# A change to a kernel

A Trainium2 kernel in raw Bass. Each change is traced through the code before it is run; then its result is given, and at the end why.

## The inputs

From the reference program:

~~~python
kernel_name = 'mk_adaln_d1_jaxref_r8_9aa6c8'
~~~

The reference program's inputs, by name, type and shape:

~~~text
L0_attn_u: float32 [4, 512, 256]
L0_attn_W_in: float32 [4640, 256]
L0_attn_conv_w: float32 [4352, 1, 4]
L0_attn_conv_b: float32 [4352]
L0_attn_z_bias: float32 [256]
L0_attn_D: float32 [32]
L0_attn_W_out: float32 [256, 256]
L0_ffn_W1: float32 [1024, 256]
L0_ffn_W2: float32 [256, 1024]
L0_ffn_W3: float32 [1024, 256]
L0_c: float32 [4, 256]
L0_wmod: float32 [256, 1536]
~~~

## The kernel

This version passes the check below. Parts that the changes do not touch are left out, as marked.

~~~python
from contextlib import ExitStack
import concourse.bass as bass
from concourse import mybir
F32 = mybir.dt.float32
F32R = mybir.dt.float32r
BF16 = mybir.dt.bfloat16
ALU = mybir.AluOpType
ACT = mybir.ActivationFunctionType
P = 128
B, L, D = 4, 512, 256
NH, HD, NS = 32, 8, 64
HID = 1024
TAPS = 4
KT = D // P
CH = L // P
TT = B * CH
JH = 4
NG = NH // JH
GT = 4
GC = JH * HD
NM = HID // P
# ... lines 22 to 31 stand in the diff
        def sem(name):
            return ctx.enter_context(nc.semaphore(name))
        ps = ctx.enter_context(nc.psum_tensor("ps", [P, 8, BANK], F32))
        ht_hi = sb("ht_hi", [P, KT, B * L], F32R)
        ht_lo = sb("ht_lo", [P, KT, B * L], F32R)
        x_tok = sb("x_tok", [P, TT, D], F32)
        cst = sb("cst", [P, 5, P], F32)
        ident, triu, strict, ones, hadamard = (cst[:, i, :] for i in range(5))
# ... lines 40 to 43 left out
        zb_sb = sb("zb_sb", [P, 2], F32)
        gates = sb("gates", [P, B, 2, D], F32)
        shift = sb("shift", [P, 2, KT, B], F32)
        scale1 = sb("scale1", [P, 2, KT, B], F32)
        stats = sb("stats", [P, CH, 6], F32)
        meanvar = sb("meanvar", [P, CH, 2], F32)
# ... lines 50 to 56 stand in the diff
        u_sb = sb("u_sb", [P, TT, D], F32, reg_a)
        xn = sb("xn", [P, 2, CH, D], F32, reg_a)
        wx_raw = sb("wx_raw", [P, 2, KT, P], F32, reg_a)
        wx_hi = sb("wx_hi", [P, 2, KT, P], F32R, reg_a)
        wx_lo = sb("wx_lo", [P, 2, KT, P], F32R, reg_a)
        h32 = sb("h32", [P, KT, L], F32, reg_a)
# ... lines 63 to 65 left out
        w2_hi = sb("w2_hi", [P, NM, D], F32R)
        w2_lo = sb("w2_lo", [P, NM, D], F32R)
        reg_b = ExitStack()
        c_sb = sb("c_sb", [P, KT, B], F32, reg_b)
        c_exp = sb("c_exp", [P, KT, B], F32, reg_b)
        c_silu = sb("c_silu", [P, KT, B], F32, reg_b)
# ... lines 72 to 80 stand in the diff
        wg_hi = sb("wg_hi", [P, GT, KT, P], F32R, reg_b)
        wg_lo = sb("wg_lo", [P, GT, KT, P], F32R, reg_b)
        cw_act = sb("cw_act", [P, GT, 2], F32, reg_b)
        cw_dve = sb("cw_dve", [P, GT, 3], F32, reg_b)
        p_slot = sb("p_slot", [P, TT, JH], F32, reg_b)
        acc = sb("acc", [P, 2, GT, L], F32, reg_b)
        decay = sb("decay", [P, JH, L], F32, reg_b)
        reg_c = ExitStack()
# ... lines 89 to 95 stand in the diff
        sp_a = sb("sp_a", [P, B, CH, NH], F32, reg_c)
        reg_c.close()
        mix = sb("mix", [P, JH, L], F32, reg_b)
        b_tok = sb("b_tok", [P, 2, 3 * P], F32, reg_b)
        yt_sb = sb("yt_sb", [2 * GC, L], F32, reg_b)
        xds = sb("xds", [P, 2, NV, GC], F32, reg_b)
        st_sb = sb("st_sb", [P, 2, 3, GC], F32, reg_b)
        xs = sb("xs", [P, 2, JH * (P + HD)], F32, reg_b)
        y_off = sb("y_off", [P, 3, GC], F32, reg_b)
        reg_b.close()
        hid_hi = sb("hid_hi", [P, NM, L], F32R)
        yv = sb("yv", [P, CH, D], F32)
        u2 = sb("u2", [P, CH, D], F32)
        sz = sb("sz", [P, KT, L], F32)
        gy = sb("gy", [P, KT, L], F32)
        hid_lo = sb("hid_lo", [P, NM, L], F32R)
        hid = sb("hid", [P, 2, L], F32)
        silu_sb = sb("silu_sb", [P, 2, L], F32)
        xn2 = sb("xn2", [P, CH, D], F32)
        h32b = sb("h32b", [P, KT, L], F32)
        h2_hi = sb("h2_hi", [P, KT, L], F32R)
        h2_lo = sb("h2_lo", [P, KT, L], F32R)
# ... lines 118 to 130 stand in the diff
        up_mm silu_done hid_done hhi2 hlo2 down_mm out_mul x2_done
        """.split()
        s = {n: sem(n) for n in names}
        block = ctx.enter_context(nc.Block())
        @block.sync
        def _(sp):
            def load(dst, src, name):
                sp.dma_start(dst, src).then_inc(s[name], 16)
            u_b = u.rearrange("(b c p) d -> b p c d", b=B, p=P)
            out_b = out.rearrange("(b c p) d -> b p c d", b=B, p=P)
            load(c_sb[:], c_t, "ld_c")
            load(u_sb[:, 0:CH, :], u_b[0], "ld_u0")
            load(cst[:], consts, "ld_cst")
            load(wmod_sb[:, :, 0:2 * D], wmod[:, :, 0:2 * D], "ld_wmod")
            load(wx_raw[:], w_x, "ld_wx")
            load(wa_raw[:], w_a, "ld_wa")
            load(conv_sb[:], conv, "ld_conv")
            for b in range(1, B):
# ... lines 149 to 165 stand in the diff
                if b:
                    sp.wait_ge(s["x1_done"], 2 * b)
                load(u2[:], u_b[b], "ld_res")
            for b in range(B):
                sp.wait_ge(s["x2_done"], SLOTS + CH * (b + 1))
                sp.dma_start(out_b[b], x_tok[:, b * CH:(b + 1) * CH, :]).then_inc(s["st_out"], 16)
            sp.wait_ge(s["st_out"], 16 * B)
        @block.tensor
        def _(pe):
            mm = nc.tensor.matmul
            def split_mm(o, w_hi, w_lo, x_hi, x_lo, first, last):
                mm(o, w_hi, x_hi, start=first, stop=False)
                mm(o, w_hi, x_lo, start=False, stop=False)
                return mm(o, w_lo, x_hi, start=False, stop=last)
            def modulation(kinds, bank):
                pe.wait_ge(s["c_silu_done"], 1)
                for k, kind in enumerate(kinds):
                    for m in range(KT):
                        o = ps[:, bank, (2 * k + m) * B:(2 * k + m + 1) * B]
                        for kt in range(KT):
                            i = mm(o, wmod_sb[:, kt, kind * D + m * P:kind * D + (m + 1) * P], c_silu[:, kt, :],
                                   start=(kt == 0), stop=(kt == KT - 1))
                i.then_inc(s["mod_mm"], 1)
            def norm_transposes(b):
# ... lines 190 to 192 left out
                for c in range(CH):
                    for kt in range(KT):
                        i = nc.tensor.transpose(ps[:, 2 + kt, c * P:(c + 1) * P],
                                                xn[:, b % 2, c, kt * P:(kt + 1) * P], ident)
                i.then_inc(s["lnT_mm"], 1)
            def gate_rows(b):
                if b < 2:
                    pe.wait_ge(s["h32_done"], KT * B)
                else:
                    pe.wait_ge(s["gate_ev"], b - 1)
# ... lines 203 to 206 left out
                i.then_inc(s["gate_mm"], 1)
# ... lines 208 to 237 left out
            pe.wait_ge(s["ld_cst"], 16)
            norm_transposes(0)
            pe.wait_ge(s["ld_wmod"], 16)
            modulation((0, 1), 0)
            pe.wait_ge(s["mod_ev"], 2)
# ... lines 243 to 251 left out
            pe.wait_ge(s["ld_wmod2"], 16)
            modulation((3, 4), 7)
            pe.wait_ge(s["c_rows_done"], KT * B)
# ... lines 255 to 258 left out
            pe.wait_ge(s["mod_ev"], 4)
            mm(ps[:, 7, :], triu, sp_a[:].rearrange("p b c h -> p (b c h)"), start=True,
               stop=True).then_inc(s["ptok_mm"], 1)
            pe.wait_ge(s["xtok_ev"], 2 * B)
            for c in range(CH - 1):
                for t in range(CH - 1 - c):
                    v = V0[c] + t
                    o = ps[:, 4 + v // 3, (v % 3) * B * NH:(v % 3 + 1) * B * NH]
                    i = mm(o, strict, sp_a[:, :, c, :], start=True, stop=(t == 0))
                    for k in range(t):
                        i = mm(o, ones, sp_a[:, :, c + 1 + k, :], start=False, stop=(k == t - 1))
# ... lines 270 to 283 stand in the diff
            def b_transposes(q, b, p, first):
                pe.wait_ge(s["taps"], 12 * q + 3 * (p + 1))
                if not first or p:
                    pe.wait_ge(s["bt_ev"], 2 * q + p)
                for c in range(CH - 1):
# ... lines 289 to 299 stand in the diff
                    pe.wait_ge(s["mixed"], 4 * q + 2 * p)
                for c in range(CH):
                    for a in range(2):
                        i = mm(ps[:, 2 + a, c * P:(c + 1) * P],
                               acc[NS * a:NS * (a + 1), b % 2, p, c * P:(c + 1) * P],
                               acc[NS * a:NS * (a + 1), b % 2, 2 + p, c * P:(c + 1) * P],
                               start=True, stop=True)
                        if c == CH - 1:
                            i.then_inc(s["score"], 1)
            def states(q, b):
                pe.wait_ge(s["bt_ev"], 2 * q + 2)
                pe.wait_ge(s["xds_done"], 3 * q + 3)
                for p in range(2):
                    for c in range(CH - 1):
                        n = CH - 1 - c
                        o = ps[:, 6, 3 * P + p * 48 + c * 16:3 * P + (p + 1) * 48]
                        i = mm(o, b_tok[:, p, c * P:(c + 1) * P],
                               xds[:, b % 2, V0[c]:V0[c] + n, 16 * p:16 * (p + 1)],
                               start=(c == 0), stop=(c == CH - 2))
                i.then_inc(s["state"], 1)
            def inter(q, b, first):
                pe.wait_ge(s["st_copy"], 2 * q + 2)
# ... lines 322 to 324 left out
                for c in range(1, CH):
                    for p in range(2):
                        i = mm(ps[GC:2 * GC, 7, c * P:(c + 1) * P], st_sb[:, p, c - 1, :],
                               acc[:, b % 2, 2 + p, c * P:(c + 1) * P], start=(p == 0), stop=(p == 1))
                i.then_inc(s["inter"], 1)
            def intra(q, b):
                pe.wait_ge(s["xs_done"], q + 1)
                pe.wait_ge(s["mixed"], 4 * q + 4)
# ... lines 333 to 338 left out
            def y_transposes(q):
                pe.wait_ge(s["yt_ev"], 2 * q + 2)
                pe.sem_inc(s["pe_waits"], 1)
# ... lines 342 to 346 left out
            def w2_transform(n):
                if n < 2:
                    pe.wait_ge(s["taps"], NG * B * GT * 3)
                else:
                    pe.wait_ge(s["mixed"], NG * B * JH)
                mm(ps[:, n, :], hadamard, stage[:, NM * D + n * BANK:NM * D + (n + 1) * BANK], start=True,
                   stop=True).then_inc(s["w2_mm"], 1)
            def z_project(b, zt):
                if not isinstance(b, int):
# ... lines 356 to 360 left out
                for kt in range(KT):
                    x0 = ht_hi[:, kt, bass.ds(b * L, L)]
                    x1 = ht_lo[:, kt, bass.ds(b * L, L)]
                    i = split_mm(ps[:, zt, :], wz_hi[:, zt, kt, :], wz_lo[:, zt, kt, :], x0, x1, kt == 0, kt == KT - 1)
                i.then_inc(s["z_mm"], 1)
            def step(g, b, gq=None, gr=None):
                bq, br = (b - 1) % B, (b - 2) % B
                q = gq * B + bq if gq is not None else None
                r = gr * B + br if gr is not None else None
                first = r is None
                project = g is not None
                if not project:
                    pe.wait_ge(s["bfly"], 6)
# ... lines 374 to 381 stand in the diff
                    w2_transform(0)
# ... lines 383 to 390 stand in the diff
                    proj(g, b, 1)
                else:
                    w2_transform(1)
                if r is not None:
                    y_transposes(r)
                if q is not None:
                    scores(q, bq, 1, first)
                if project:
                    proj(g, b, 2)
                else:
                    z_project(0, 0)
                if q is not None:
                    states(q, bq)
                if project:
                    proj(g, b, 3)
                else:
# ... lines 407 to 433 stand in the diff
                for b in range(B):
                    step(g, b, gq=(g - 1 if b == 0 else g), gr=(g - 1 if b < 2 else g))
            step(None, 0, gq=NG - 1, gr=NG - 1)
            intra(NG * B - 1, B - 1)
            def yT_transposes(b, bank):
                if isinstance(b, int):
                    src = x_tok[:, b * CH:(b + 1) * CH, :]
                    pe.wait_ge(s["y_done"], (NG - 1) * B + b + 1)
# ... lines 442 to 445 left out
                for kt in range(KT):
                    for c in range(CH):
                        i = nc.tensor.transpose(ps[:, bank + kt, c * P:(c + 1) * P], src[:, c, kt * P:(kt + 1) * P], ident)
                    i.then_inc(s["yT_mm"], 1)
            def out_project(b, bank):
                pe.wait_ge(s["gated"], KT * (b + 1))
                for c in range(CH):
                    for kt in range(KT):
                        i = mm(ps[:, bank + c // 2, (c % 2) * D:(c % 2 + 1) * D], gy[:, kt, c * P:(c + 1) * P],
# ... lines 455 to 457 left out
            def norm2_transposes(b):
                pe.wait_ge(s["xn2_done"], CH * (b + 1))
                for kt in range(KT):
                    for c in range(CH):
                        i = nc.tensor.transpose(ps[:, 6 + kt, c * P:(c + 1) * P], xn2[:, c, kt * P:(kt + 1) * P], ident)
                    i.then_inc(s["lnT2"], 1)
            def up(b, fronts):
# ... lines 465 to 467 left out
                for m in range(NM):
                    if m >= 2:
                        pe.wait_ge(s["hid_done"], b * NM + m - 1)
                    for half in range(2):
                        for kt in range(KT):
                            i = split_mm(ps[:, 2 * half + m % 2, :], w13_hi[:, m, half, kt, :],
# ... lines 474 to 476 left out
            def down(b, c):
# ... lines 478 to 480 left out
                for m in range(NM):
                    i = split_mm(ps[:, 4 + c % 2, 0:D], hid_hi[:, m, c * P:(c + 1) * P], hid_lo[:, m, c * P:(c + 1) * P],
                                 w2_hi[:, m, :], w2_lo[:, m, :], m == 0, m == NM - 1)
                i.then_inc(s["down_mm"], 1)
            def ffn_step(b, normed, ahead):
# ... lines 486 to 491 left out
                down(b, 0)
                if ahead:
                    yT_transposes(b + 2, 2)
                down(b, 1)
                if ahead:
# ... lines 497 to 503 stand in the diff
            y_transposes(NG * B - 1)
            pe.wait_ge(s["ld_wo"], 16)
            out_project(0, 4)
            z_project(1, 0)
            z_project(1, 1)
            pe.wait_ge(s["w2_split"], 4)
            yT_transposes(1, 2)
            pe.wait_ge(s["y_done"], NG * B)
            norm2_transposes(0)
            out_project(1, 2)
            with pe.Fori(0, B - 2) as b:
# ... lines 515 to 518 left out
        def _(act):
            af = nc.scalar.activation
            act.wait_ge(s["ld_c"], 16)
            af(c_exp[:], c_sb[:], ACT.Exp, scale=-1.0).then_inc(s["c_exp_done"], 1)
            def h_parts(b):
                act.wait_ge(s["lnT_mm"], b + 1)
                for kt in range(KT):
# ... lines 526 to 528 left out
                    af(h32[:, kt, :], ps[:, 2 + kt, :], ACT.Identity, bias=shift[:, 0, kt, b:b + 1],
                       scale=scale1[:, 0, kt, b:b + 1]).then_inc(s["h32_done"], 1)
                for kt in range(KT):
                    act.wait_ge(s["h32_done"], KT * b + kt + 1)
                    nc.scalar.copy(ht_hi[:, kt, b * L:(b + 1) * L], h32[:, kt, :]).then_inc(s["hhi_done"], 1)
# ... lines 534 to 540 left out
            def x_evacuate(b):
                for xt in range(2):
                    n = 2 * b + xt
                    act.wait_ge(s["xT_mm"], n + 1)
                    nc.scalar.copy(x_tok[:, b * CH:(b + 1) * CH, xt * P:(xt + 1) * P],
                                   ps[:, 4 + xt, :].rearrange("p (c m) -> p c m", c=CH)).then_inc(s["xtok_ev"], 1)
            act.wait_ge(s["mod_ev"], 2)
            act.wait_ge(s["ld_conv"], 16)
# ... lines 549 to 555 left out
            def gate_size(b):
                act.wait_ge(s["gate_mm"], b + 1)
                af(gates[:, b].rearrange("p k d -> p (k d)"), ps[:, 2 + b % 2, :], ACT.Abs).then_inc(s["gate_abs"], 1)
            act.wait_ge(s["a_mm"], 1)
            af(a_abs[:], ps[:, 6, :], ACT.Abs).then_inc(s["abs_done"], 1)
            act.wait_ge(s["abs_done"], 1)
            af(a_exp[:], a_abs[:], ACT.Exp, scale=-1.0).then_inc(s["aexp_done"], 1)
            act.wait_ge(s["aexp_done"], 1)
            af(a_exp[:], a_exp[:], ACT.Ln, bias=1.0).then_inc(s["aln_done"], 1)
            x_evacuate(B - 1)
            act.wait_ge(s["p_copy"], 1)
            af(e_tok[:].rearrange("p t h -> p (t h)"), ps[:, 7, :], ACT.Exp, scale=-1.0).then_inc(s["e_done"], 1)
            act.wait_ge(s["dk_mm"], 1)
            for k in range(2):
# ... lines 570 to 595 stand in the diff
                af(decay[:, j, :], decay[:, j, :], ACT.Exp, scale=-1.0).then_inc(s["exp_done"], 1)
            def inter_evacuate(r, start):
                act.wait_ge(s["inter"], r + 1)
                if not start:
                    act.wait_ge(s["y_tok"], r)
                nc.scalar.copy(yt_sb[GC:2 * GC, P:], ps[GC:2 * GC, 7, P:]).then_inc(s["yt_ev"], 1)
            def intra_evacuate(r):
                act.wait_ge(s["intra"], r + 1)
                nc.scalar.copy(yt_sb[0:GC, :], ps[0:GC, 7, :]).then_inc(s["yt_ev"], 1)
            def w2_upper(n):
                act.wait_ge(s["w2_mm"], n + 1)
                nc.scalar.copy(w2_hi[:, 2 * n:2 * n + 2, :].rearrange("p m d -> p (m d)"),
                               ps[:, n, :]).then_inc(s["w2_hi_done"], 1)
            def step(g, b, attend=True, project=True, gq=None, gr=None, first=False):
                bq = (b - 1) % B
                q = gq * B + bq if attend else None
                first_r = isinstance(gr, int) and gr == 0 and b == 2
                if project and b == 0:
                    if attend:
                        act.wait_ge(s["tap0"], g * (GT * B))
                    nc.scalar.copy(cw_act[:], conv_sb[:, bass.ds(g * GT, GT), TAPS - 1:TAPS + 1]).then_inc(s["cwa"], 1)
                if project and b == 1:
                    act.wait_ge(s["exp_done"], g * 4 * B) if not (isinstance(g, int) and g == 0) else None
                    nc.scalar.mul(p_slot[:], p_tok[:, :, bass.ds(g * JH, JH)], -1.0).then_inc(s["p_sl"], 1)
                    act.wait_ge(s["p_sl"], g + 1)
                if attend:
                    b_evacuate(q, 0)
                    decays(q, bq, 0, first)
                if gr is not None:
                    inter_evacuate(gr * B + (b - 2) % B, first_r)
                if project:
                    if b == 0:
                        act.wait_ge(s["cwa"], g + 1)
# ... lines 629 to 631 left out
                if attend:
                    decays(q, bq, 1, first)
                if gr is not None:
                    intra_evacuate(gr * B + (b - 2) % B)
                if attend:
                    decays(q, bq, 2, first)
# ... lines 638 to 642 left out
                if attend:
                    decays(q, bq, 3, first)
# ... lines 645 to 647 left out
            act.wait_ge(s["xT_mm"], 2 * B)
            nc.scalar.copy(cw_act[:], conv_sb[:, 0:GT, TAPS - 1:TAPS + 1]).then_inc(s["cwa"], 1)
            act.wait_ge(s["cwa"], 1)
            last_tap(0, 0, 0)
            last_tap(0, 0, 1)
            gate_size(2)
            gate_size(3)
            last_tap(0, 0, 2)
            last_tap(0, 0, 3)
            for b in range(1, B):
                step(0, b, gq=0, gr=(None if b == 1 else 0), first=(b == 1))
            with act.Fori(1, NG) as g:
                for b in range(B):
                    step(g, b, gq=(g - 1 if b == 0 else g), gr=(g - 1 if b < 2 else g))
            step(None, 0, gq=NG - 1, gr=NG - 1, project=False)
            def silu_gate(b):
                for zt in range(2):
                    act.wait_ge(s["z_mm"], 2 * b + zt + 1)
                    if not (isinstance(b, int) and b == 0):
                        act.wait_ge(s["gated"], KT * (b - 1) + zt + 1)
                    af(sz[:, zt, :], ps[:, zt, :], ACT.Silu, bias=zb_sb[:, zt:zt + 1]).then_inc(s["silu_z"], 1)
            def h2_parts(b):
                for kt in range(KT):
                    act.wait_ge(s["lnT2"], KT * b + kt + 1)
                    af(h32b[:, kt, :], ps[:, 6 + kt, :], ACT.Identity, bias=shift[:, 1, kt, bass.ds(b, 1)],
                       scale=scale1[:, 1, kt, bass.ds(b, 1)]).then_inc(s["h32b_done"], 1)
                for kt in range(KT):
                    act.wait_ge(s["h32b_done"], KT * b + kt + 1)
                    nc.scalar.copy(h2_hi[:, kt, :], h32b[:, kt, :]).then_inc(s["h2hi_done"], 1)
            def hidden(b):
                for m in range(NM):
                    n = b * NM + m
                    act.wait_ge(s["up_mm"], n + 1)
                    af(silu_sb[:, m % 2, :], ps[:, m % 2, :], ACT.Silu).then_inc(s["silu_done"], 1)
                    act.wait_ge(s["hid_done"], n + 1)
                    nc.scalar.copy(hid_hi[:, m, :], hid[:, m % 2, :]).then_inc(s["hhi2"], 1)
            act.wait_ge(s["ld_zb"], 16)
            inter_evacuate(NG * B - 1, False)
            silu_gate(0)
            intra_evacuate(NG * B - 1)
# ... lines 688 to 699 left out
        def _(dve):
            ts = nc.vector.tensor_scalar
            tt = nc.vector.tensor_tensor
            stt = nc.vector.scalar_tensor_tensor
            dve.wait_ge(s["c_exp_done"], 1)
            ts(c_exp[:], c_exp[:], 1.0, None, ALU.add).then_inc(s["c_one"], 1)
            dve.wait_ge(s["c_one"], 1)
            nc.vector.reciprocal(c_exp[:], c_exp[:]).then_inc(s["c_rec"], 1)
            dve.wait_ge(s["c_rec"], 1)
            tt(c_silu[:], c_sb[:], c_exp[:], ALU.mult).then_inc(s["c_silu_done"], 1)
            dve.wait_ge(s["c_silu_done"], 1)
            def normalise(src, dst, n, names):
# ... lines 712 to 714 left out
                for c in range(CH):
                    dve.wait_ge(s[st], n * CH + c + 1)
                    dve.sem_inc(s["dve_waits"], 1)
# ... lines 718 to 729 left out
            def taps(a, bank, w, name, n, between=()):
                for k in range(TAPS - 1):
                    d = k + 1
                    if k:
                        dve.wait_ge(s[name], n + k)
                    stt(a[:, d:], ps[:, bank, 0:L - d], w[:, TAPS - 1 - d:TAPS - d], a[:, d:], ALU.mult,
                        ALU.add).then_inc(s[name], 1)
                    if k < len(between):
                        between[k]()
# ... lines 739 to 743 left out
            def modulation(n):
                dve.wait_ge(s["mod_mm"], n + 1)
                mod = ps[:, 7 * n, 0:2 * KT * B].rearrange("p (k m b) -> p k m b", k=2, m=KT)
                nc.vector.tensor_copy(shift[:, n], mod[:, 0]).then_inc(s["mod_ev"], 1)
                ts(scale1[:, n], mod[:, 1], 1.0, None, ALU.add).then_inc(s["mod_ev"], 1)
            def gate_rows(b):
                gp = ps[:, 2 + b % 2, :]
                gt = gates[:, b].rearrange("p k d -> p (k d)")
                sign = xn[:, b % 2, 0:2, :].rearrange("p c d -> p (c d)")
                dve.wait_ge(s["gate_abs"], b + 1)
                if b < 2:
                    dve.wait_ge(s["lnT_mm"], B)
                else:
                    dve.wait_ge(s["gate_ev"], b - 1)
                ts(sign, gp, 0.0, 2.0, ALU.is_ge, ALU.mult).then_inc(s["gate_sign"], 1)
                ts(gt, gt, 0.25, None, ALU.max).then_inc(s["gate_sign"], 1)
                dve.wait_ge(s["gate_sign"], 2 * b + 2)
                stt(gt, sign, -1.0, gt, ALU.add, ALU.mult).then_inc(s["gate_ev"], 1)
            norm1(0)
            dve.wait_ge(s["ld_wx"], 16)
            nc.vector.tensor_copy(wx_hi[:], wx_raw[:]).then_inc(s["wx_split"], 1)
            dve.wait_ge(s["wx_split"], 1)
            tt(wx_lo[:], wx_raw[:], wx_hi[:].bitcast(F32), ALU.subtract).then_inc(s["wx_split"], 1)
            modulation(0)
            dve.wait_ge(s["ld_wa"], 16)
            nc.vector.tensor_copy(wa_hi[:], wa_raw[:]).then_inc(s["wa_split"], 1)
            dve.wait_ge(s["wa_split"], 1)
            tt(wa_lo[:], wa_raw[:], wa_hi[:].bitcast(F32), ALU.subtract).then_inc(s["wa_split"], 1)
            norm1(1)
            for kt in range(KT):
                for b in range(B):
                    nc.vector.tensor_copy(c_rows[:, kt, b, :],
# ... lines 776 to 782 stand in the diff
                dve.wait_ge(s["ld_conv"], 16)
                x_taps(b)
            dve.wait_ge(s["aln_done"], 1)
            stt(sp_a[:].rearrange("p b c h -> p (b c h)"), ps[:, 6, :], 0.0, a_exp[:], ALU.max,
                ALU.add).then_inc(s["sp_done"], 1)
# ... lines 788 to 802 stand in the diff
                dve.wait_ge(s["score"], 4 * q + j + 1)
                dve.wait_ge(s["masked"], 4 * q + j + 1)
                if not first:
                    dve.wait_ge(s["intra"], q)
                tt(mix[:, j, :], ps[:, 2 + j % 2, :], decay[:, j, :], ALU.mult).then_inc(s["mixed"], 1)
# ... lines 808 to 814 stand in the diff
                    src = ps[NS * a:NS * (a + 1), 6, 3 * P:3 * P + 96].rearrange("n (p t w) -> n p t w", p=2, t=3)
                    for p in range(2):
                        k = 2 * HD * p + HD * a
                        i = nc.vector.tensor_copy(st_sb[NS * a:NS * (a + 1), p, :, k:k + HD],
                                                  src[:, p, :, HD * a:HD * (a + 1)])
                    i.then_inc(s["st_copy"], 1)
            def y_combine(gq, q, b):
                x = x_tok[:, b * CH:(b + 1) * CH, bass.ds(gq * GC, GC)]
                x_later = x_tok[:, b * CH + 1:(b + 1) * CH, bass.ds(gq * GC, GC)]
                y = ps[:, 7, 0:2 * P].rearrange("p (c k w) -> p c k w", c=CH, k=2)
                def from_earlier():
                    dve.wait_ge(s["y_tok"], q + 1)
                    e = e_tok[:, b * CH + 1:(b + 1) * CH, bass.ds(gq * JH, JH)]
                    tt(y_off[:].rearrange("p c (j e) -> p c j e", j=JH),
                       y[:, 1:, 1].rearrange("p c (j e) -> p c j e", j=JH),
                       e.unsqueeze(3).to_broadcast([P, 3, JH, HD]), ALU.mult).then_inc(s["yoff_done"], 1)
                def inside():
                    dve.wait_ge(s["xd_done"], q + 1)
                    tt(x, y[:, :, 0], x, ALU.add).then_inc(s["y_mid"], 1)
                def total():
                    dve.wait_ge(s["yoff_done"], q + 1)
                    dve.wait_ge(s["y_mid"], q + 1)
                    tt(x_later, x_later, y_off[:], ALU.add).then_inc(s["y_done"], 1)
                return from_earlier, inside, total
            def w2_lower(n):
# ... lines 840 to 842 left out
                tt(w, ps[:, n, :], h.bitcast(F32), ALU.subtract).then_inc(s["w2_split"], 1)
            def step(g, b, attend=True, project=True, gq=None, gr=None, first=False):
                bq = (b - 1) % B
                q = gq * B + bq if attend else None
                if project and b == 0:
                    if attend:
                        dve.wait_ge(s["taps"], g * (3 * GT * B))
                    nc.vector.tensor_copy(cw_dve[:], conv_sb[:, bass.ds(g * GT, GT), 0:3]).then_inc(s["cwd"], 1)
                if project:
                    if b == 0:
                        dve.wait_ge(s["cwd"], g + 1)
# ... lines 854 to 872 left out
            nc.vector.tensor_copy(cw_dve[:], conv_sb[:, 0:GT, 0:3]).then_inc(s["cwd"], 1)
            dve.wait_ge(s["cwd"], 1)
# ... lines 875 to 886 left out
            def gate(b):
                for kt in range(KT):
# ... lines 889 to 893 left out
                    tt(gy[:, kt, :], ps[:, bank + kt, :], sz[:, kt, :], ALU.mult).then_inc(s["gated"], 1)
            def residual1(b):
# ... lines 896 to 898 left out
                for h in range(2):
# ... lines 900 to 904 left out
                    tt(ga_out[:, h], o, ga, ALU.mult).then_inc(s["res_mul"], 1)
# ... lines 906 to 910 left out
            def norm2(b):
                dve.wait_ge(s["ld_c"], 16)
# ... lines 913 to 916 left out
            def h2_low(b):
                for kt in range(KT):
                    dve.wait_ge(s["h2hi_done"], KT * b + kt + 1)
                    tt(h2_lo[:, kt, :], h32b[:, kt, :], h2_hi[:, kt, :].bitcast(F32),
                       ALU.subtract).then_inc(s["h2lo_done"], 1)
            def hidden(b):
                for m in range(NM):
# ... lines 924 to 926 left out
                    tt(hid[:, m % 2, :], ps[:, 2 + m % 2, :], silu_sb[:, m % 2, :], ALU.mult).then_inc(s["hid_done"], 1)
# ... lines 928 to 930 left out
            def hidden_low(n, m):
                dve.wait_ge(s["hhi2"], n + 1)
                tt(hid_lo[:, m, :], hid[:, m % 2, :], hid_hi[:, m, :].bitcast(F32), ALU.subtract).then_inc(s["hlo2"], 1)
            def residual2(b, c):
# ... lines 935 to 939 left out
                tt(t, ps[:, 4 + c % 2, 0:D].unsqueeze(1), gates[:, bass.ds(b, 1), 1, :], ALU.mult).then_inc(s["out_mul"], 1)
                dve.wait_ge(s["out_mul"], SLOTS + n + 1)
                tt(x, x, t, ALU.add).then_inc(s["x2_done"], 1)
# ... lines 943 to 968 left out
            with dve.Fori(0, B - 2) as b:
# ... lines 970 to 973 left out
        def _(pool):
            gp = nc.gpsimd
            def await_unit(name, value):
                pool.wait_ge(s[name], value)
                pool.sem_inc(s["pool_waits"], 1)
            gp.memset(minus_half[:], -0.5).then_inc(s["half_set"], 1)
            pool.wait_ge(s["half_set"], 1)
            def split_tile(g, t):
                n = (g * GT + t) * 2
                gp.tensor_copy(wg_hi[:, t], wg_raw[:, t]).then_inc(s["w_split"], 1)
                await_unit("w_split", n + 1)
                gp.tensor_tensor(wg_lo[:, t], wg_raw[:, t], wg_hi[:, t].bitcast(F32), ALU.subtract).then_inc(s["w_split"], 1)
            def inverse_root(n, eps_name, name):
                await_unit(eps_name, n + 1)
                gp.tensor_tensor(rstd[:], vareps[:], minus_half[:], ALU.pow).then_inc(s[name], 1)
            def h_low(b):
                for kt in range(KT):
                    pool.wait_ge(s["hhi_done"], KT * b + kt + 1)
                    gp.tensor_tensor(ht_lo[:, kt, b * L:(b + 1) * L], h32[:, kt, :],
                                     ht_hi[:, kt, b * L:(b + 1) * L].bitcast(F32), ALU.subtract).then_inc(s["hlo_done"], 1)
            inverse_root(0, "eps1", "rs")
            for b in range(B):
                if b + 1 < B:
                    inverse_root(b + 1, "eps1", "rs")
                h_low(b)
# ... lines 999 to 1006 stand in the diff
            gp.tensor_tensor(wz_lo[:], wz_raw[:], wz_hi[:].bitcast(F32), ALU.subtract).then_inc(s["wz_split"], 1)
            pool.wait_ge(s["ld_d"], 16)
            def scale_x(gq, q, b, first, second):
                if not first:
                    await_unit("state", q)
                for c in range(CH - 1):
                    n = CH - 1 - c
                    xc = x_tok[:, b * CH + c:b * CH + c + 1, bass.ds(gq * GC, GC)]
                    x4 = xc.rearrange("p t (j e) -> p t j e", j=JH).to_broadcast([P, n, JH, HD])
                    d4 = dec[:, V0[c]:V0[c] + n, b, bass.ds(gq * JH, JH)].unsqueeze(3).to_broadcast([P, n, JH, HD])
                    o4 = xds[:, b % 2, V0[c]:V0[c] + n, :].rearrange("p t (j e) -> p t j e", j=JH)
                    gp.tensor_tensor(o4, x4, d4, ALU.mult).then_inc(s["xds_done"], 1)
                if not (first or second):
                    await_unit("intra", q - 1)
                x = x_tok[:, b * CH:(b + 1) * CH, bass.ds(gq * GC, GC)]
                own = xs[:, b % 2].rearrange("p (j n) -> p j n", j=JH)[:, :, 0:P]
                own = own.rearrange("p j (c w) -> p c j w", c=CH)[:, :, :, 0:HD]
                gp.tensor_copy(own, x.rearrange("p c (j e) -> p c j e", j=JH)).then_inc(s["xs_done"], 1)
                await_unit("xs_done", q + 1)
                await_unit("xds_done", 3 * q + 3)
                x4 = x.rearrange("p c (j e) -> p c j e", j=JH)
                d4 = d_sb[:, bass.ds(gq * JH, JH)].unsqueeze(1).unsqueeze(3).to_broadcast([P, CH, JH, HD])
                gp.tensor_tensor(x4, x4, d4, ALU.mult).then_inc(s["xd_done"], 1)
            def mask(q, j):
                await_unit("exp_done", 4 * q + j + 1)
                v = decay[:, j, :].rearrange("p (c l) -> p c l", c=CH)
                gp.affine_select(out=v, in_=v, compare_op=ALU.is_ge, fill=0.0, base=0, pattern=[[0, CH], [1, P]],
                                 channel_multiplier=-1).then_inc(s["masked"], 1)
            def step(g, b, gq, first=False, split=False):
                bq = (b - 1) % B
# ... lines 1037 to 1040 left out
                if split:
                    await_unit("ld_wg", (g + 2) * 16)
                    for t in range(2):
                        await_unit("proj", (g * B + B - 1) * GT + t + 1)
# ... lines 1045 to 1047 left out
                if split:
                    for t in range(2, 4):
                        await_unit("proj", (g * B + B - 1) * GT + t + 1)
                        split_tile(g + 1, t)
            pool.wait_ge(s["dec_done"], 1)
# ... lines 1053 to 1055 left out
            for b in range(1, B):
                step(0, b, 0, first=(b == 1), split=(b == B - 1))
                if b == 1:
# ... lines 1059 to 1061 left out
                    pool.wait_ge(s["gate_ev"], B)
                for m in range(3 * (b - 1), min(3 * b, NM)):
                    gp.tensor_copy(w13_hi[:, m], w13r[:, m]).then_inc(s["w13_hi_done"], 1)
                    pool.wait_ge(s["w13_hi_done"], m + 1)
                    gp.tensor_tensor(w13_lo[:, m], w13r[:, m], w13_hi[:, m].bitcast(F32),
                                     ALU.subtract).then_inc(s["w13_split"], 1)
# ... lines 1068 to 1071 left out
            def butterfly(k):
# ... lines 1073 to 1077 left out
                gp.tensor_tensor(dst[:, :, 0], src[:, :, 0], src[:, :, 1], ALU.add).then_inc(s["bfly"], 1)
                gp.tensor_tensor(dst[:, :, 1], src[:, :, 0], src[:, :, 1], ALU.subtract).then_inc(s["bfly"], 1)
# ... lines 1080 to 1086 left out
            def y_values(b):
                gp.tensor_copy(yv[:], x_tok[:, bass.ds(b * CH, CH), :]).then_inc(s["yv_done"], 1)
# ... lines 1089 to 1094 left out
def _layout(i):
# ... lines 1096 to 1099 left out
    nb = NH * NS
# ... lines 1101 to 1103 left out
    bt = tiles(w_in[D:D + nb]).reshape(P, NG, 2, KT, P)
    ct = tiles(w_in[D + nb:D + 2 * nb]).reshape(P, NG, 2, KT, P)
    taps = np.concatenate([conv_w, f["L0_attn_conv_b"][:, None]], axis=1)
    xc = taps[:D].reshape(2, P, TAPS + 1)
    bc = taps[D:D + nb].reshape(NG, 2, P, TAPS + 1)
    cc = taps[D + nb:].reshape(NG, 2, P, TAPS + 1)
    groups = np.concatenate([bc, cc], axis=1).reshape(NG * GT, P, TAPS + 1)
    w1, w3 = (tiles(f[n]) for n in ("L0_ffn_W1", "L0_ffn_W3"))
    n = np.arange(P)
    had = np.array([[1.0]])
    while len(had) < P:
        had = np.block([[had, had], [had, -had]])
    consts = np.stack([np.eye(P), n[:, None] <= n[None, :], n[:, None] > n[None, :], np.ones((P, P)),
                       had / np.sqrt(HID)], axis=1).astype(np.float32)
    return {
        "u": f["L0_attn_u"].reshape(B * L, D),
        "w_bc": np.concatenate([bt, ct], axis=2).transpose(1, 0, 2, 3, 4),
# ... lines 1121 to 1123 left out
        "conv": np.concatenate([groups, xc], axis=0).transpose(1, 0, 2),
        "d_rows": np.broadcast_to(f["L0_attn_D"], (P, NH)),
        "z_bias": f["L0_attn_z_bias"].reshape(2, P).T,
        "w_out": k_major(f["L0_attn_W_out"]),
        "w13": np.stack([w1, w3], axis=2).reshape(P, -1),
        "w2": f["L0_ffn_W2"].T.reshape(NM, P, D).transpose(1, 0, 2).reshape(P, -1),
# ... lines 1130 to 1136 stand in the diff
    import concourse.bacc as _bacc
    from concourse import mybir as _mybir
    from concourse.bass_utils import run_bass_kernel_spmd as _run
    nc = _bacc.Bacc("TRN2", target_bir_lowering=False, num_devices=1)
    arrays, args = {}, []
    for name, a in _layout(inputs).items():
        a = _np.ascontiguousarray(a)
# ... lines 1144 to 1149 stand in the diff
~~~

## The check

Each version is built for the chip and then run in the instruction-level simulator with its race detector on. The run must end, and the outputs must be finite and agree with the reference within bounds. A version can fail by a data race, a semaphore race, a deadlock, NaN or inf, wrong values, a read of memory that it has not written, or a refusal by the build. The simulator fills memory that was never written with NaN and refuses most reads of bytes that still belong to an earlier tile.

## Change 1, to the kernel above

~~~diff
--- before.py
+++ after.py
@@ -22,10 +22,11 @@
 BANK = 512
 EPS = 1e-5
 SLOTS = 2
+PROJ_BANK = [0, 1, 4, 5]
 V0 = [0, 3, 5]
 NV = 6
 def adaln_ssm_ffn_kernel(nc, u, w_bc, w_x, w_a, w_z, conv, d_rows, z_bias, w_out, w13, w2, c_t, wmod,
-                         consts, head_hot, out):
+                         consts, out, sums_d):
     with ExitStack() as ctx:
         def sb(name, shape, dt, where=ctx):
             return where.enter_context(nc.sbuf_tensor(name, shape, dt))
@@ -50,7 +51,6 @@
         vareps = sb("vareps", [P, CH], F32)
         rstd = sb("rstd", [P, CH], F32)
         minus_half = sb("minus_half", [P, CH], F32)
-        ident_bf = sb("ident_bf", [P, P], BF16)
         stage = sb("stage", [P, 2 * NM * D], F32)
         reg_a = ExitStack()
         wmod_sb = sb("wmod_sb", [P, KT, 6 * D], F32, reg_a)
@@ -72,9 +72,7 @@
         p_tok = sb("p_tok", [P, TT, NH], F32, reg_b)
         e_tok = sb("e_tok", [P, TT, NH], F32, reg_b)
         dec = sb("dec", [P, NV, B, NH], F32, reg_b)
-        pT = sb("pT", [3 * NH, TT * P], BF16, reg_b)
-        sel = sb("sel", [3 * NH, NH, P], BF16, reg_b)
-        hot_sb = sb("hot_sb", [3 * NH, NH], F32, reg_b)
+        sums = sb("sums", [P, JH, L], F32, reg_b)
         conv_sb = sb("conv_sb", [P, NG * GT + 2, TAPS + 1], F32, reg_b)
         d_sb = sb("d_sb", [P, NH], F32, reg_b)
         wg_raw = sb("wg_raw", [P, GT, KT, P], F32, reg_b)
@@ -89,7 +87,7 @@
         c_rows = sb("c_rows", [P, KT, B, P], F32, reg_c)
         a_abs = sb("a_abs", [P, TT * NH], F32, reg_c)
         a_exp = sb("a_exp", [P, TT * NH], F32, reg_c)
-        parts = sb("parts", [P, TT, 3, NH], BF16, reg_c)
+        sums_t = sb("sums_t", [P, L], F32, reg_c)
         wa_raw = sb("wa_raw", [P, KT, NH], F32, reg_c)
         wa_hi = sb("wa_hi", [P, KT, NH], F32R, reg_c)
         wa_lo = sb("wa_lo", [P, KT, NH], F32R, reg_c)
@@ -118,13 +116,13 @@
         ga_out = stage[:, 0:4 * D].rearrange("p (n c d) -> p n c d", n=2, c=2)
         gb_out = stage[:, 4 * D:6 * D].rearrange("p (n c d) -> p n c d", n=2, c=1)
         names = """
-        ld_c ld_wmod ld_wmod2 ld_u0 ld_u1 ld_u2 ld_u3 ld_cst ld_wx ld_wa ld_conv ld_hot sel_done ld_d ld_wg ld_wz ld_zb ld_wo
+        ld_c ld_wmod ld_wmod2 ld_u0 ld_u1 ld_u2 ld_u3 ld_cst ld_wx ld_wa ld_conv ld_sum0 ld_sum1 ld_sum2 ld_sum3 st_sums ld_d ld_wg ld_wz ld_zb ld_wo
         ld_w13 ld_w2 ld_res st_out
-        c_exp_done c_one c_rec c_silu_done c_rows_done mod_mm mod_ev gate_mm gate_abs gate_sign gate_ev ident_done
+        c_exp_done c_one c_rec c_silu_done c_rows_done mod_mm mod_ev gate_mm gate_abs gate_sign gate_ev
         bnst bnag eps1 rs half_set xn_done lnT_mm h32_done hhi_done hlo_done wx_split wa_split wz_split
         xp_mm xtap xtaps xT_mm xtok_ev a_mm abs_done aexp_done aln_done sp_done ptok_mm dk_mm
-        e_done dec_done p_copy part_step parts_done pT_mm pT_ev st_zero
-        wraw_free w_split cwa cwd p_sl pool_waits dve_waits pe_waits proj tap0 taps bt bt_ev csb diff_done exp_done score mixed state st_copy masked
+        e_done dec_done p_copy sumsT_mm sumsT_ev st_zero
+        wraw_free w_split cwa cwd p_sl pool_waits dve_waits pe_waits proj tap0 taps bt bt_ev diff_done exp_done score mixed state st_copy masked
         xds_done xs_done xd_done inter intra yt_ev y_tok xs_zero yoff_done y_mid y_done
         w13_hi_done w13_split bfly w2_mm w2_hi_done w2_split
         yv_done z_mm yT_mm silu_z gated oproj res_mul x1_done bn2 ag2 eps2 rs2 xn2_done lnT2 h32b_done h2hi_done h2lo_done
@@ -149,17 +147,39 @@
                 load(u_sb[:, b * CH:(b + 1) * CH, :], u_b[b], f"ld_u{b}")
             load(wg_raw[:], w_bc[0], "ld_wg")
             load(wmod_sb[:, :, 2 * D:], wmod[:, :, 2 * D:], "ld_wmod2")
-            load(hot_sb[:], head_hot, "ld_hot")
             load(d_sb[:], d_rows, "ld_d")
             load(wz_raw[:], w_z, "ld_wz")
             load(zb_sb[:], z_bias, "ld_zb")
             load(wo_sb[:], w_out, "ld_wo")
             load(stage[:], w13, "ld_w13")
-            with sp.Fori(1, NG) as g:
+            sp.wait_ge(s["sumsT_ev"], 1)
+            for c in range(CH):
+                sp.dma_start(sums_d.rearrange("(b h) (c l) -> c h b l", b=B, c=CH)[c],
+                             sums_t[c * NH:(c + 1) * NH, :].rearrange("h (b l) -> h b l", b=B)).then_inc(s["st_sums"], 16)
+            sp.wait_ge(s["st_sums"], 16 * CH)
+            def load_sums(g, b, first=False):
+                q = g * B + b
+                for j in range(JH):
+                    if not first:
+                        sp.wait_ge(s["diff_done"], 4 * q + j - 3)
+                    row = sums_d[bass.ds(b * NH + g * JH + j, 1), :]
+                    sp.dma_start(sums[:, j, :], row.to_broadcast([P, L])).then_inc(s[f"ld_sum{j}"], 16)
+            def load_group(g):
                 sp.wait_ge(s["w_split"], g * (2 * GT))
                 sp.dma_start(wg_raw[:], w_bc[bass.ds(g, 1)].rearrange("a p t k m -> p (a t) k m")).then_inc(s["ld_wg"], 16)
+            load_sums(0, 0, first=True)
+            load_group(1)
+            for b in range(1, B):
+                load_sums(0, b)
             sp.wait_ge(s["w13_split"], NM)
             load(stage[:, 0:NM * D], w2, "ld_w2")
+            with sp.Fori(1, NG - 1) as g:
+                for b in range(B):
+                    load_sums(g, b)
+                    if b == 1:
+                        load_group(g + 1)
+            for b in range(B):
+                load_sums(NG - 1, b)
             sp.wait_ge(s["xd_done"], NG * B)
             sp.wait_ge(s["proj"], NG * B * GT)
             for b in range(B):
@@ -270,14 +290,12 @@
             i.then_inc(s["dk_mm"], 1)
             def proj(g, b, t):
                 n = (g * B + b) * GT + t
-                if isinstance(g, int) and g == 0 and b == 0 and t < 2:
-                    pass
-                else:
-                    pe.wait_ge(s["taps"], (n - 1) * 3)
+                if not (isinstance(g, int) and g == 0 and b == 0):
+                    pe.wait_ge(s["taps"], (n - GT + 1) * 3)
                 if b == 0:
                     pe.wait_ge(s["w_split"], (g * GT + t) * 2 + 2)
                 for kt in range(KT):
-                    i = split_mm(ps[:, t % 2, :], wg_hi[:, t, kt, :], wg_lo[:, t, kt, :],
+                    i = split_mm(ps[:, PROJ_BANK[t], :], wg_hi[:, t, kt, :], wg_lo[:, t, kt, :],
                                  ht_hi[:, kt, b * L:(b + 1) * L], ht_lo[:, kt, b * L:(b + 1) * L],
                                  kt == 0, kt == KT - 1)
                 i.then_inc(s["proj"], 1)
@@ -289,11 +307,6 @@
                     i = nc.tensor.transpose(ps[:, 6, c * P:(c + 1) * P],
                                             acc[:, b % 2, p, c * P:(c + 1) * P], ident)
                 i.then_inc(s["bt"], 1)
-            def running_sums(g, q, b, j, first):
-                if not first or j >= 2:
-                    pe.wait_ge(s["diff_done"], 4 * q + j - 1)
-                mm(ps[:, 4 + j % 2, :], sel[:, bass.ds(g * JH + j, 1), :].rearrange("p a m -> p (a m)"),
-                   pT[:, b * L:(b + 1) * L], start=True, stop=True).then_inc(s["csb"], 1)
             def scores(q, b, p, first):
                 pe.wait_ge(s["taps"], 12 * q + 3 * (3 + p))
                 if not first or p:
@@ -374,8 +387,6 @@
                     pe.wait_ge(s["wz_split"], 2)
                 if q is not None:
                     b_transposes(q, bq, 0, first)
-                    running_sums(gq, q, bq, 0, first)
-                    running_sums(gq, q, bq, 1, first)
                 if project:
                     proj(g, b, 0)
                 else:
@@ -383,8 +394,6 @@
                 if r is not None:
                     intra(r, br)
                 if q is not None:
-                    running_sums(gq, q, bq, 2, first)
-                    running_sums(gq, q, bq, 3, first)
                     scores(q, bq, 0, first)
                     b_transposes(q, bq, 1, first)
                 if project:
@@ -407,27 +416,26 @@
                     z_project(0, 1)
                 if q is not None:
                     inter(q, bq, first)
+            pe.wait_ge(s["p_copy"], 1)
+            for b in range(B):
+                i = nc.tensor.transpose(ps[:, 6, b * P:(b + 1) * P],
+                                        p_tok[:, b * CH:(b + 1) * CH, :].rearrange("p c h -> p (c h)"), ident)
+            i.then_inc(s["sumsT_mm"], 1)
             pe.wait_ge(s["xtaps"], 3 * 2 * B)
             proj(0, 0, 0)
             proj(0, 0, 1)
-            pe.wait_ge(s["parts_done"], 1)
-            pe.wait_ge(s["e_done"], 1)
-            part_ps = ps[:, 6:8, :].rearrange("p k n -> p (k n)").bitcast(BF16)
-            for t in range(TT):
-                i = nc.tensor.transpose(part_ps[0:3 * NH, t * P:(t + 1) * P],
-                                        parts[:, t, :, :].rearrange("p k h -> p (k h)"), ident_bf[:])
-            i.then_inc(s["pT_mm"], 1)
             gate_rows(2)
             gate_rows(3)
+            pe.wait_ge(s["dec_done"], 1)
             proj(0, 0, 2)
             proj(0, 0, 3)
-            pe.wait_ge(s["pT_ev"], 2)
+            pe.wait_ge(s["sumsT_ev"], 1)
+            pe.wait_ge(s["e_done"], 1)
             pe.wait_ge(s["gate_ev"], B)
             pe.wait_ge(s["dec_done"], 1)
             pe.wait_ge(s["p_copy"], 1)
             pe.wait_ge(s["st_zero"], 1)
             pe.wait_ge(s["xs_zero"], 1)
-            pe.wait_ge(s["sel_done"], 1)
             for b in range(1, B):
                 step(0, b, gq=0, gr=(None if b == 1 else 0))
             with pe.Fori(1, NG) as g:
@@ -497,7 +505,7 @@
                     out_project(b + 2, 2)
                 down(b, 2)
                 down(b, 3)
-            pe.wait_ge(s["diff_done"], NG * B * JH)
+            pe.wait_ge(s["taps"], NG * B * GT * 3)
             yT_transposes(0, 4)
             w2_transform(2)
             w2_transform(3)
@@ -570,26 +578,24 @@
                 i = af(dec[:, 3 * k:3 * k + 3, :, :].rearrange("p v b h -> p (v b h)"), ps[:, 4 + k, 0:3 * B * NH],
                        ACT.Exp, scale=-1.0)
             i.then_inc(s["dec_done"], 1)
+            act.wait_ge(s["sumsT_mm"], 1)
+            nc.scalar.copy(sums_t[:], ps[:, 6, :]).then_inc(s["sumsT_ev"], 1)
             gate_size(0)
             gate_size(1)
-            act.wait_ge(s["pT_mm"], 1)
-            for k in range(2):
-                nc.scalar.copy(pT[:, k * 1024:(k + 1) * 1024],
-                               ps[0:3 * NH, 6 + k, :].bitcast(BF16)).then_inc(s["pT_ev"], 1)
             def last_tap(g, b, t):
                 n = (g * B + b) * GT + t
                 act.wait_ge(s["proj"], n + 1)
-                af(acc[:, b % 2, t, :], ps[:, t % 2, :], ACT.Identity, bias=cw_act[:, t, 1:2],
+                af(acc[:, b % 2, t, :], ps[:, PROJ_BANK[t], :], ACT.Identity, bias=cw_act[:, t, 1:2],
                    scale=cw_act[:, t, 0:1]).then_inc(s["tap0"], 1)
             def b_evacuate(q, p):
                 act.wait_ge(s["bt"], 2 * q + p + 1)
                 nc.scalar.copy(b_tok[:, p, :], ps[:, 6, 0:3 * P]).then_inc(s["bt_ev"], 1)
             def decays(q, b, j, first):
-                act.wait_ge(s["csb"], 4 * q + j + 1)
+                act.wait_ge(s[f"ld_sum{j}"], 16 * (q + 1))
                 if not first:
                     act.wait_ge(s["mixed"], 4 * q + j - 3)
                 for c in range(CH):
-                    i = af(decay[:, j, c * P:(c + 1) * P], ps[:, 4 + j % 2, c * P:(c + 1) * P], ACT.Relu,
+                    i = af(decay[:, j, c * P:(c + 1) * P], sums[:, j, c * P:(c + 1) * P], ACT.Relu,
                            bias=p_slot[:, b * CH + c, j:j + 1])
                 i.then_inc(s["diff_done"], 1)
                 act.wait_ge(s["diff_done"], 4 * q + j + 1)
@@ -776,7 +782,6 @@
                                           c_silu[:, kt, b:b + 1].to_broadcast([P, P])).then_inc(s["c_rows_done"], 1)
             nc.vector.memset(st_sb[:], 0.0).then_inc(s["st_zero"], 1)
             nc.vector.memset(xs[:], 0.0).then_inc(s["xs_zero"], 1)
-            nc.vector.tensor_copy(ident_bf[:], ident).then_inc(s["ident_done"], 1)
             for b in range(B):
                 if b + 2 < B:
                     norm1(b + 2)
@@ -788,15 +793,6 @@
             modulation(1)
             dve.wait_ge(s["ptok_mm"], 1)
             nc.vector.tensor_copy(p_tok[:].rearrange("p t h -> p (t h)"), ps[:, 7, :]).then_inc(s["p_copy"], 1)
-            dve.wait_ge(s["p_copy"], 1)
-            rest = a_abs[:].rearrange("p (t h) -> p t h", h=NH)
-            nc.vector.tensor_copy(parts[:, :, 0, :], p_tok[:]).then_inc(s["part_step"], 1)
-            dve.wait_ge(s["part_step"], 1)
-            tt(rest, p_tok[:], parts[:, :, 0, :], ALU.subtract).then_inc(s["part_step"], 1)
-            dve.wait_ge(s["part_step"], 2)
-            nc.vector.tensor_copy(parts[:, :, 1, :], rest).then_inc(s["part_step"], 1)
-            dve.wait_ge(s["part_step"], 3)
-            tt(parts[:, :, 2, :], rest, parts[:, :, 1, :], ALU.subtract).then_inc(s["parts_done"], 1)
             gate_rows(0)
             gate_rows(1)
             def mix_head(q, j, first):
@@ -808,7 +804,7 @@
             def conv_tile(g, b, t, between=()):
                 n = (g * B + b) * GT + t
                 dve.wait_ge(s["tap0"], n + 1)
-                taps(acc[:, b % 2, t, :], t % 2, cw_dve[:, t, :], "taps", 3 * n, between)
+                taps(acc[:, b % 2, t, :], PROJ_BANK[t], cw_dve[:, t, :], "taps", 3 * n, between)
             def copy_states(q, first):
                 dve.wait_ge(s["state"], q + 1)
                 for a in range(2):
@@ -999,8 +995,6 @@
             pool.wait_ge(s["ld_wg"], 16)
             for t in range(GT):
                 split_tile(0, t)
-            pool.wait_ge(s["ld_hot"], 16)
-            gp.tensor_copy(sel[:], hot_sb[:].unsqueeze(2).to_broadcast([3 * NH, NH, P])).then_inc(s["sel_done"], 1)
             pool.wait_ge(s["ld_wz"], 16)
             gp.tensor_copy(wz_hi[:], wz_raw[:]).then_inc(s["wz_split"], 1)
             pool.wait_ge(s["wz_split"], 1)
@@ -1130,7 +1124,6 @@
         "c_t": f["L0_c"].T.reshape(KT, P, B).transpose(1, 0, 2),
         "wmod": f["L0_wmod"].reshape(KT, P, 6 * D).transpose(1, 0, 2),
         "consts": consts,
-        "head_hot": np.tile(np.eye(NH, dtype=np.float32), (3, 1)),
     }
 def kernel(**inputs):
     import numpy as _np
@@ -1144,6 +1137,7 @@
         arrays[f"in_{name}"] = a
         args.append(nc.dram_tensor(f"in_{name}", a.shape, _mybir.dt.from_np(a.dtype), kind="ExternalInput").ap())
     args.append(nc.dram_tensor("out_0", (B * L, D), _mybir.dt.float32, kind="ExternalOutput").ap())
+    args.append(nc.dram_tensor("running_sums", (B * NH, L), _mybir.dt.float32).ap())
     adaln_ssm_ffn_kernel(nc, *args)
     r = _run(nc, [arrays], core_ids=[0])
     return r.results[0]["out_0"].reshape(B, L, D)
~~~

### Trace

1. The hunks in order.
- PROJ_BANK = [0,1,4,5]; the kernel gains a DRAM tensor `sums_d` and loses `head_hot`.
- `ident_bf`, `pT`, `sel` and `hot_sb` go. `sums` (8192 B per partition) enters reg_b.
- In reg_c `parts` (3072 B) becomes `sums_t` (2048 B).
- Semaphores: `ld_sum0..3`, `st_sums`, `sumsT_mm` and `sumsT_ev` come; `csb`, `pT_*`, `sel_done` and others go.
- SP stores `sums_t` to `sums_d`, broadcasts rows into `sums`, and reorders the `w2` and `wg_raw` loads.
- PE: `proj` uses four banks, `running_sums` goes, four transposes go into bank 6, and the waits change.
- PE's tail waits on `taps` in place of `diff_done`.
- ACT copies bank 6 to `sums_t`, and `decays` reads `sums`.
- DVE loses the `parts` chain, and Pool loses `sel`.
- The host code allocates `running_sums`.

2. Layout of the sums. The transpose of `p_tok[:, b*CH:(b+1)*CH, :]` gives partition (c h), column b*128+l. The store for c takes partitions 32c..32c+31 as h, b, l and writes row b*32+h, column c*128+l. `load_sums` reads row b*32+g*4+j, which is head g*4+j over 512 tokens. The values match what the decays need. All partition steps are on dim 0, which is legal.

3. Can the row reads see an unfinished store? SP runs `sp.wait_ge(s["st_sums"], 16 * CH)`: four DMAs, 64, the full total, so no partial count can pass. The DRAM read after write is ordered.

4. `ld_sum{j}` with two DMAs in flight? The load for q waits `diff_done` ≥ 4q+j-3. For q=1, j=0 that is 1, which ACT reaches only after waiting `ld_sum0` ≥ 16 and reading `sums[:,0]`. For q=31, j=3 it is 124, the last Relu of q=30. One load per slot is in flight, and the overwrite follows the read.

5. Deadlock on SP? `load_sums(0,3)` needs `diff_done` up to 12, reached by decays of q=2 in step(0,3). `load_group(1)` needs `w_split` 8, given by the first split. The Pool split in step(0,3) needs `ld_wg` 32, which is already issued. `w13_split` ≥ 8 comes after Pool's step(0,3), which needs no q=3 load. Then g=1..6 load groups 2..7, each waiting (g+1)*8, which is set at the end of the previous group. The last four loads serve g=7. No cycle appears in the printed lines.

6. PROJ_BANK. For n=4 the wait is `taps` ≥ 3, tile 0 done; for n=127 it is 372, tile 123 done. Each bank has its last reader finished. For banks 4 and 5 in the first batch, `dec_done` ≥ 1 stands before `proj(0, 0, 2)`, and ACT's exps are the last readers of the dk sums. In the tail, `yT_transposes(0, 4)` follows `taps` ≥ 384. Closed.

7. Bank 6. DVE's `sp_a` stt reads bank 6 before `p_copy` in DVE order, and ACT's `a_abs` read precedes it through `aln_done`. The transposes wait `p_copy`. PE waits `sumsT_ev` before the first `b_transposes` writes bank 6. Closed.

8. Space. Removed: 256+4096+8192+128 = 12672 B, and 1024 B in reg_c. Added: 8192 B. It shrinks. Counted from reg_b's base, later tiles in it shift by 4224 B, so end-phase aliases change. There `u2` (20480–24576) meets `wg_hi`/`wg_lo`, covered by SP's wait on all of `proj`. `sz` ends at 28672, over `cw_dve`, and its writer follows `z_mm`, which follows PE's wait on `taps` 384 in `w2_transform(0)`. The waits in front of `y_values` are left out.

9. The reg_c aliases, as bytes from its base: `c_rows` 0–4096, `a_abs` –6144, `a_exp` –8192, `sums_t` 8192–10240, `wa_*` –11008, `sp_a` –13056. After `reg_c.close()`: `mix` 0–8192, `b_tok` (2*384*4 = 3072) 8192–11264, `yt_sb` –13312, `xds` –14848, `st_sb` –15616, then `xs`. The early memsets of `st_sb` and `xs` begin at 14848, above 13056, so they touch nothing live. But `sums_t` lies wholly under `b_tok`.

10. Who orders the first write of `b_tok` after the last read of `sums_t`? The readers are the four SP DMAs, issued after `sumsT_ev` ≥ 1 and complete only at `st_sums` 64. The writer is ACT in step(0,1): `b_evacuate(q, 0)`, whose only wait is `act.wait_ge(s["bt"], 2 * q + p + 1)`, i.e. `bt` ≥ 1. After it comes `decays(q, bq, 0, first)`, with the wait on `ld_sum0` ≥ 16. That wait would imply `st_sums` 64, but it stands behind the write.

11. Can `bt` carry the order? PE's `b_transposes(0,0)` waits `taps` ≥ 3, and before the steps PE waits `sumsT_ev`, `e_done`, `gate_ev`, `dec_done`, `p_copy`, `st_zero` and `xs_zero`. `sumsT_ev` signals that ACT wrote `sums_t`, which releases the DMAs; it says nothing of their end. `taps` comes from DVE after `tap0` and `proj`, and none of these descend from `st_sums`. Only SP waits on `st_sums`. Its later increments are `ld_sum*` (ACT, in `decays`), `ld_wg` 32 (Pool, step(0,3)), `ld_w2`, `ld_res` and `st_out`. The unprinted lines are unchanged, so none can name `st_sums` or `ld_sum*`. No path reaches `b_evacuate(0,0)`.

12. Was the old tenant safe? `parts` at 8192–11264 was read by PE transposes, and PE issued `b_transposes` only after waiting `pT_ev`, which ACT raised after `pT_mm`. That chain went with the hunk. A DMA reader now replaces the PE reader, and the ordering of a DMA that the Trainium skill's DMA page gives a kernel author is the completion semaphore.

13. Would it also change values? Between `sumsT_ev` and `b_evacuate(0,0)` ACT runs gate copies and four last taps, and the DMAs may well finish in that time. So the data may come out right, while the conflict stays unordered.

14. Weighing: layout, banks, loads and SP's waits hold. The one fault is a write-after-read of `b_tok` over `sums_t` between ACT and the SP store DMAs. A race detector should meet it at the first `b_evacuate`, before any value could show. The doubt is whether the detector reports by ordering alone or needs actual overlap in time. The forecast is a data race.

Verdict before the run: it fails with a data race (chance of passing: 14 in 100).

### Result

The version failed with a data race.

~~~text
RaceCondition: Single-core race (core 0)
WRITE(b_tok) without proper synchronization with prior op READ(sums_t) that updates st_sums to 16, but this WRITE only waited on st_sums >= 0. The prior op is SDMA packets on HWDGE queue of SP (qSPDynamicHW) engines 0,1,2,3,4,5,6,7,8,9,10,11,12,13,14,15 (#17 on engine 0).
Prior Instruction I-70 :  SP DMACopy wait:S[sumsT_ev]>=1 out=[dt.float32@running_sums_set:[[512, 32], [16384, 4], [1, 128]]] in=[dt.float32@sums_t_set:[[512, 32], [128, 4], [1, 128]]] queue=qSPDynamicHW mode=Copy oob_is_err=True cce_op=AluOpType.bypass single_packet=False ant_dge_precooked=True  update:S[st_sums]+=16
Current Instruction I-2565 : ACT TensorCopy wait:S[bt]>=1 out=[dt.float32@b_tok_set:[[768, 128], [1, 384]]] in=[dt.float32@ps_set+3072:[[4096, 128], [1, 384]]]  update:S[bt_ev]++1
~~~

## Trying a fix

Steps 10 and 11 already found this fault. I-70 is an SP store reading `sums_t`, which raises `st_sums` by 16; I-2565 is the `b_evacuate(0, 0)` copy, waiting only on `bt` >= 1. ACT needs `st_sums` >= `16 * CH`, 64, once before its steps.

~~~diff
--- before.py
+++ after.py
@@ -661,4 +661,5 @@
             last_tap(0, 0, 2)
             last_tap(0, 0, 3)
+            act.wait_ge(s["st_sums"], 16 * CH)
             for b in range(1, B):
                 step(0, b, gq=0, gr=(None if b == 1 else 0), first=(b == 1))
~~~

The wait counts all four stores at their full total before ACT first writes `b_tok`, the only tile laid over `sums_t`. SP issues the stores after `sumsT_ev`, which ACT raised earlier, so no cycle arises, and no later increment of `st_sums` exists. No space changes. The remaining risk is a second fault hidden behind the first, such as a shifted end-phase alias or a reused `ld_sum` slot; the recount of both finds them ordered. Chance of passing: 83 in 100.

The patched version passed the check.

The run confirms that the full count of `st_sums` orders the stores before the `b_tok` write; the patched version was not run on a chip. It cures the fault and undoes nothing, though the `p_slot` multiply now also waits for the stores. The forecast's "the only tile laid over `sums_t`" is false: in the end phase `h32b` covers those bytes too, and ACT writes it after this wait. Its claim that the end-phase aliases are ordered rests partly on left-out lines.

## Why change 1 failed

The deciding rule is on the Trainium skill's DMA page: only the full completion count says that a DMA has finished. A semaphore that released the stores does not show their end.

In the passing kernel `parts` lay under `b_tok`, at the same offset from reg_c's base. Its last readers were PE transposes, and ACT, the writer of `b_tok`, had waited for them itself with the removed `act.wait_ge(s["pT_mm"], 1)`.

On a chip an early write could put `b_tok` data into `running_sums` and spoil the decays; whether timing allows it was not run.

The trace in hindsight. The forecast was right. Steps 9 to 11 decided it: the byte map, the wait that stands before the write, and the finding that only SP waits on `st_sums`. The result settles the doubt in step 14: the detector reported by missing ordering. Step 13's guess that the DMAs may finish in time was not run. Step 8 left the waits before `y_values` open, as they are not printed; the patched version passed with that layout.

To carry over. When a change makes a DMA the reader of a scratch tile whose bytes are reused later, check that the engine first writing the new tenant waits, directly or through a chain, on that DMA's full completion count. A semaphore that merely released the DMA, or a wait placed after the write, does not order it.
